# A change to a kernel

A Trainium2 kernel in raw Bass. Each change is traced through the code before it is run; then its result is given, and at the end why.

## The kernel

This version passes the check below. Parts that the changes do not touch are left out, as marked.

~~~python
import numpy as np
import concourse.bass as bass
from concourse import mybir
from contextlib import ExitStack
F32 = mybir.dt.float32
BF16 = mybir.dt.bfloat16
I32 = mybir.dt.int32
ALU = mybir.AluOpType
ACT = mybir.ActivationFunctionType
AX = mybir.AxisListType
LAYERS = [0, 1, 2, 3, 4, 5, 6, 7, 8, 9, 10, 11]
B, S, D = 8, 256, 128
P = 128
TB = S // P
NT = B * TB
XB = 2
SK, DK = 512, 96
KT = SK // P
LN_EPS = 1e-5
class Links:
    def __init__(self, eng, sem, base=0):
        self.eng, self.sem, self.base, self.n = eng, sem, base, 0
    def mark(self, ins):
        ins.then_inc(self.sem, 1)
        self.n += 1
    def wait(self):
        self.eng.wait_ge(self.sem, self.base + self.n)
    def __call__(self, ins):
        self.mark(ins)
        self.wait()
class Model:
    def __init__(self, nc, dram, out, ctx):
        self.nc, self.dram, self.out, self.ctx = nc, dram, out, ctx
# ... lines 34 to 36 left out
        self.ident = self.sb("ident", [P, P], F32)
        self.identb = self.sb("identb", [P, P], BF16)
        self.half = self.sb("minus_half", [P, 64], F32)
    def sb(self, name, shape, dt=F32):
        return self.ctx.enter_context(self.nc.sbuf_tensor(name, shape, dt))
def rows(ap):
    return ap.rearrange("(a d) -> a d", a=1)
# ... lines 44 to 46 left out
        _, _, sem = allocators(nc, es, "setup")
        pool_chain = sem("pool_chain")
# ... lines 49 to 74 left out
def wait(eng, sem, count):
    if not isinstance(count, int) or count > 0:
        eng.wait_ge(sem, count)
class Norm:
    def __init__(self, sb, tag="", n=TB):
        self.n = n
        self.stats = sb(f"stats{tag}", [P, n, 6])
        self.s, self.d, self.m2, self.q = (sb(f"{v}{tag}", [P, n]) for v in ("msum", "mdif", "m2", "msq"))
        self.mean, self.veps, self.rstd = (sb(f"{v}{tag}", [P, n]) for v in ("mean", "veps", "rstd"))
def dve_moments(nc, link, w, xs, width, eps):
    for t, x in enumerate(xs):
        link.mark(nc.vector.bn_stats(w.stats[:, t], x))
    link.wait()
    n = len(xs)
    me, mo, ve, vo = w.stats[:, 0:n, 1], w.stats[:, 0:n, 4], w.stats[:, 0:n, 2], w.stats[:, 0:n, 5]
    link.mark(nc.vector.tensor_tensor(w.s[:, 0:n], me, mo, ALU.add))
    link.mark(nc.vector.tensor_tensor(w.d[:, 0:n], me, mo, ALU.subtract))
    link(nc.vector.tensor_tensor(w.m2[:, 0:n], ve, vo, ALU.add))
    link.mark(nc.vector.tensor_scalar(w.mean[:, 0:n], w.s[:, 0:n], 0.5, None, ALU.mult))
    link.mark(nc.vector.tensor_tensor(w.q[:, 0:n], w.d[:, 0:n], w.d[:, 0:n], ALU.mult))
    link(nc.vector.tensor_scalar(w.m2[:, 0:n], w.m2[:, 0:n], 1.0 / width, eps, ALU.mult, ALU.add))
    return nc.vector.scalar_tensor_tensor(w.veps[:, 0:n], w.q[:, 0:n], 0.25, w.m2[:, 0:n], ALU.mult, ALU.add)
# ... lines 97 to 108 left out
def pool_rsqrt(nc, m, w, n=TB):
    return nc.gpsimd.tensor_tensor(w.rstd[:, 0:n], w.veps[:, 0:n], m.half[:, 0:n], ALU.pow)
# ... lines 111 to 116 left out
    def sem(name):
        sems.append(nc.alloc_semaphore(name=f"{pre}_{name}"))
        return sems[-1]
    sb = lambda name, shape, dt=F32: es.enter_context(nc.sbuf_tensor(f"{pre}_{name}", shape, dt))
    ps = lambda name, shape, dt=F32: es.enter_context(nc.psum_tensor(f"{pre}_{name}", shape, dt))
# ... lines 122 to 131 left out
    FIRST, LAST = -1, NN + 6
# ... lines 133 to 144 left out
        for half in range(2):
# ... lines 146 to 155 left out
        sb, ps, sem = allocators(nc, es, pre)
        wq, wk, wv = sb("wq", [P, H * DH]), sb("wk", [P, H * DH]), sb("wv", [P, H * DH])
        wo = sb("wo", [P, NP, D])
        if causal:
            bo, mask, maskb = sb("bo", [P, D]), sb("mask", [P, P]), sb("maskb", [P, P], BF16)
# ... lines 161 to 167 left out
        eps, veps, rstd = sb("eps", [P, TB]), sb("veps", [P, TB]), sb("rstd", [P, TB])
        h, hT = [sb(f"hn{i}", [P, TB, D]) for i in range(2)], [sb(f"hT{i}", [P, S]) for i in range(2)]
        qk = [sb(f"qk{i}", [P, NP, 2, S]) for i in range(2)]
        V = [sb(f"V{i}", [P, TB, H * DH]) for i in range(2)]
        mx, negm, ssum, inv = (sb(v, [P, 4, TB, 2]) for v in ("mx", "negm", "ssum", "inv"))
        rinv = [sb(f"rinv{i}", [P, TB, 2, DH]) for i in range(3)]
        pr = [sb(f"pr{i}", [P, 2, TB, S]) for i in range(3)]
        prT = [sb(f"prT{i}", [P, 2, 2 * S]) for i in range(2)]
        spread, aoT = [sb(f"spread{i}", [P, S]) for i in range(2)], [sb(f"aoT{i}", [P, NP, S]) for i in range(2)]
        psS = [ps(f"psS{i}", [P, TB, S]) for i in range(3)]
        psT = [ps(f"psT{i}", [P, 2 * S]) for i in range(2)]
        psOR = ps("psOR", [P, 2, S])
        psA = [ps(f"psA{i}", [P, 2, S]) for i in range(2)]
# ... lines 181 to 534 left out
def layer_attention_heads8(m, pre, wq, wk, wv, wo, bq, bk, bv, bo, keys, scale, from_ctx, head_major=False, clamp=None):
    nc = m.nc
    H, DH = 16, 8
    PARTS = 3
    PAIR = PARTS * PARTS * DH
    ROWS = PAIR + PARTS
    NKT = keys // P
    NU = NKT // 2
    HG, HW = 4, 32
    NG = H // HG
    CK = DK if from_ctx else D
    SPB = keys // 256
    HH = H // 2
    NREG = 1 + PARTS
    NB, NV, NC = (3, 3, 3) if from_ctx else (4, 6, 0)
# ... lines 550 to 552 left out
    NH = B * H
    LEAD, PREP, STAGE, EARLY, DVE_SPLITS = (HH + 6, 38, 7, 3, 2) if from_ctx else (HH + 10, 52, 9, 6, 3)
# ... lines 555 to 557 left out
    FIRST, LAST = -LEAD, NH + (16 if head_major else 10)
# ... lines 559 to 588 left out
    with ExitStack() as es:
        sb, ps, sem = allocators(nc, es, pre)
        wq_s, wk_s, wv_s, wo_s = sb("wq", [P, D]), sb("wk", [CK, D]), sb("wv", [CK, D]), sb("wo", [P, D])
        bq_s, bk_s = sb("bq", [P, 1]), sb("bk", [P, 1])
        bv_s, bo_s = sb("bv", [P, D]), sb("bo", [P, D])
        ctxT = sb("ctxT", [CK, NC, keys]) if from_ctx else None
        stats, moments_s = sb("stats", [P, TB, 6]), [sb(f"moments{i}", [P, TB, 2]) for i in range(2)]
        eps, veps, rstd = sb("eps", [P, TB]), sb("veps", [P, TB]), sb("rstd", [P, TB])
        h, hT = sb("h", [P, TB, D]), sb("hT", [P, S])
# ... lines 598 to 601 left out
        V = [sb(f"V{i}", [P, NKT, H, HW]) for i in range(NV)]
        ones = sb("ones", [PARTS * H, keys], BF16)
        mx = sb("mx", [P, 2, TB, H])
        negm, mp = sb("negm", [HH, S]), sb("mp", [HH, PARTS, S], BF16)
        PT = [sb(f"PT{i}", [P, NKT, S]) for i in range(NPT)]
        ot = [sb(f"ot{i}", [P, S]) for i in range(2)]
        rinv, ao, aoT = sb("rinv", [P, TB, 2 * HG]), sb("ao", [P, 2, TB, H, DH]), sb("aoT", [P, S])
        ao2 = sb("ao2", [P, NO, D]) if head_major else None
        psS = [ps(f"psS{i}", [P, 512]) for i in range(2)]
        psT = [ps(f"psT{i}", [P, 2, S]) for i in range(NPS)]
        psO, psOT, psM = ps("psO", [P, 2, S]), ps("psOT", [P, TB, 2 * HG, HW]), ps("psM", [P, 512])
        q_dram = nc.dram_tensor(f"{pre}_q_parts", (2, PARTS, DH, H, S), BF16, kind="Internal").ap()
# ... lines 614 to 624 left out
        ctx_loaded = [sem(f"ctx_loaded{i}") for i in range(NC)]
# ... lines 626 to 650 left out
            def load_ctx(b):
                await_job(sp, ("V", b - NC, 0))
                sp.dma_start(ctxT[:, b % NC], m.dram["ctx_768"][b]).then_inc(ctx_loaded[b % NC], 16)
# ... lines 654 to 781 left out
            def moments(b):
                wait(dve, var_ready, b)
                for t in range(TB):
                    link.mark(nc.vector.bn_stats(stats[:, t], m.x[:, b, t]))
                link.wait()
                wait(dve, h_ready, TB * (b - 1))
                for t in range(TB):
                    ins = nc.vector.bn_aggr(moments_s[b % 2][:, t], stats[:, t])
                    if t < TB - 1:
                        link.mark(ins)
                ins.then_inc(var_ready, 1)
# ... lines 793 to 828 left out
            def normalise(gg):
                b, half = gg // (NG // 2), gg % (NG // 2)
                dve.wait_ge(group_turned, 2 * (gg + 1))
                link(nc.vector.reciprocal(rinv[:], psOT[:, :, :, DH]))
                if half == 0 and b >= 2:
                    if head_major:
                        for i in range(NO):
                            dve.wait_ge(o_staged[i], 16 * TB * (b - 1))
                    else:
                        await_job(dve, ("A", b - 2, 0))
                nc.vector.tensor_tensor(ao[:, b % 2, :, half * 2 * HG:(half + 1) * 2 * HG, :], psOT[:, :, :, 0:DH],
                                        rinv[:][:, :, :, None].to_broadcast((P, TB, 2 * HG, DH)), ALU.mult).then_inc(ao_ready, 1)
# ... lines 841 to 873 left out
        def _(pe):
            def kv_source(b):
                return ctxT[:, b % NC] if from_ctx else hT[:]
            def run(job):
# ... lines 878 to 916 left out
                else:
                    for t in range(TO):
                        src = ao2[:, i] if head_major else ao[:, b % 2, t].rearrange("p h d -> p (h d)")
# ... lines 920 to 976 left out
        def _(act):
            if bq is not None:
                act.wait_ge(bias_scaled, 1)
            def read(job):
# ... lines 981 to 997 left out
                else:
                    whole, parts, width, staged, split_sem, high, bias, by = (
# ... lines 1000 to 1032 left out
def layer_fp4_mlp(m, pre):
    nc = m.nc
    d = m.dram
    BLK, FI = 16, 352
# ... lines 1037 to 1042 left out
    with ExitStack() as es:
        sb, ps, sem = allocators(nc, es, pre)
        WU, WD, WALL = 3 * D, 6 * D, 6 * D + FI
        w = Norm(sb, "", NT)
        nmr, warm = sb("nmr", [P, NT]), sb("warm", [P, 1])
# ... lines 1048 to 1051 left out
        hT, g = [sb(f"hT{i}", [P, S]) for i in range(2)], [sb(f"g{i}", [P, TB, FI]) for i in range(2)]
        fT = sb("fT", [P, 3, S])
        fl = lambda v: v.rearrange("p t d -> p (t d)")
        NB = {"w": WALL // BLK, "x": GT * D // BLK, "f": TB * FI // BLK}
        groups = {"w": 1, "x": XG, "f": B}
        scale = {k: tuple(sb(f"{v}_{k}", [P, groups[k], NB[k]]) for v in ("bmax", "bneg", "bdiv", "binv")) for k in groups}
# ... lines 1058 to 1065 left out
        psA, psG, psU, psF, psY = ps("psA", [P, 2, S]), ps("psG", [P, TB, 512]), ps("psU", [P, TB, 512]), ps("psF", [P, 2, 512]), ps("psY", [P, TB, D])
# ... lines 1067 to 1070 left out
        normed, sized, quantised = ({k: sem(f"{v}_{k}") for k in groups} for v in ("normed", "sized", "quantised"))
        block = es.enter_context(nc.Block())
        NLOAD = 7
# ... lines 1074 to 1086 left out
        def _(dve):
            link = Links(dve, dve_chain)
            def normalise(k, i):
                bmax, bneg, bdiv, binv = (v[:, i] for v in scale[k])
                a, n, _ = values(k, i)
                link(nc.vector.tensor_reduce(bmax, blocks(a), AX.X, ALU.max, apply_absolute_value=True))
                link.mark(nc.vector.tensor_scalar(bdiv, bmax, NUDGE / 6.0, 1e-12, ALU.mult, ALU.max))
                link(nc.vector.tensor_scalar(bneg, bmax, -1.0 / 6.0, -1e-12, ALU.mult, ALU.min))
                link(nc.vector.reciprocal(binv, bdiv))
                nc.vector.tensor_tensor(blocks(n), blocks(a), wide(k, binv), ALU.mult).then_inc(normed[k], 1)
# ... lines 1097 to 1109 left out
            xs = [m.x[:, i // TB, i % TB] for i in range(NT)]
# ... lines 1111 to 1136 left out
        def _(pe):
            def turn(b):
                pe.wait_ge(quantised["x"], b // GB + 1)
                wait(pe, hT_ready, b - 1)
                for t in range(TB):
                    ins = nc.tensor.transpose(psA[:, b % 2, t * P:(t + 1) * P], h[:, TB * b + t], m.ident[:])
                ins.then_inc(turned, 1)
# ... lines 1144 to 1227 left out
def layer_gated_recurrence(m, pre):
    nc = m.nc
    d = m.dram
    H, DH, CHUNK, FC = 16, 8, 64, 512
    NF = FC // P
# ... lines 1233 to 1236 left out
    GT, NG = 4, NT // 4
    GB, W = GT // TB, GT * P
    PROJ = 5
    Q, A, K, V, G = range(PROJ)
    COLUMN = {Q: 0, K: 1, V: 2, A: 3, G: 4}
    with ExitStack() as es:
        sb, ps, sem = allocators(nc, es, pre)
        wi, wo, wf, wp = sb("wi", [P, PROJ * D]), sb("wo", [P, D]), sb("wf", [P, FC]), sb("wp", [P, NF, D])
        n1, n2, two_c, eps_q, warm = (sb(v, [P, 1]) for v in ("n1", "n2", "two", "epsq", "warm"))
# ... lines 1246 to 1249 left out
        hT = [sb(f"hT{i}", [P, W]) for i in range(2)]
# ... lines 1251 to 1255 left out
        psA, psR, psQ = ps("psA", [P, 2, 512]), ps("psR", [P, 2, 512]), ps("psQ", [P, 512])
        psP = [ps(f"psP{i}", [P, 512]) for i in range(3)]
# ... lines 1258 to 1264 left out
        NLOAD = 6
# ... lines 1266 to 1268 left out
        def _(sp):
            col = lambda ap: ap.rearrange("(d a) -> d a", a=1)
# ... lines 1271 to 1275 left out
        def _(pool):
# ... lines 1277 to 1283 left out
            def x_root(i, part, tt):
                n = tt.stop - tt.start
                pool.wait_ge(x_moments, i + 1)
                nc.gpsimd.tensor_tensor(rr[:, part, tt], vv[:, part, tt], m.half[:, 0:n], ALU.pow).then_inc(x_rstd, 1)
# ... lines 1288 to 1315 left out
        def _(dve):
# ... lines 1317 to 1332 left out
            def scan(n):
                F, PR, ST = first[n % 2], pref[n % 2], st[n % 2]
# ... lines 1335 to 1398 left out
        def _(pe):
# ... lines 1400 to 1440 left out
            def turn(n):
                pe.wait_ge(h2_ready, GT * (n + 1))
                wait(pe, h2T_ready, n)
                for t in range(GT):
                    ins = nc.tensor.transpose(psA[:, 1, t * P:(t + 1) * P], h2[n % 2][:, t], m.ident[:])
                ins.then_inc(h2_turned, 1)
# ... lines 1447 to 1554 left out
def layer_sign_linear(m, pre):
    nc = m.nc
    LIMIT = 100.0
    NQ, QB = 4, B // 4
    QT = QB * TB
    ON_DVE = QT // 2
    with ExitStack() as es:
        sb, ps, sem = allocators(nc, es, pre)
        wT, scale, bias, ones = sb("wT", [P, D]), sb("scale", [P, D]), sb("bias", [1, D]), sb("ones", [1, P])
        stats, moments_s, eps = sb("stats", [P, QT, 6]), [sb(f"moments{i}", [P, QT, 2]) for i in range(2)], sb("eps", [P, QT])
        veps, rstd = sb("veps", [P, QT]), [sb(f"rstd{i}", [P, QT]) for i in range(2)]
        h, hT, y = sb("h", [P, NT, D]), [sb(f"hT{i}", [P, S]) for i in range(2)], [sb(f"y{i}", [P, TB, D]) for i in range(2)]
# ... lines 1567 to 1598 left out
        def _(dve):
# ... lines 1600 to 1612 left out
            def normalise(k):
                dve.wait_ge(rstd_ready, k + 1)
                for t in range(ON_DVE):
                    i = k * QT + t
                    nc.vector.tensor_scalar(h[:, i], x_tile(i), moments_s[k % 2][:, t, 0:1], rstd[k % 2][:, t:t + 1], ALU.subtract, ALU.mult).then_inc(h_dve, 1)
# ... lines 1618 to 1639 left out
        def _(pe):
            def turn(b):
                done = (b % QB + 1) * TB
                pe.wait_ge(h_dve, b // QB * ON_DVE + min(done, ON_DVE))
                wait(pe, h_pool, b // QB * (QT - ON_DVE) + max(done - ON_DVE, 0))
                wait(pe, hT_ready, b - 1)
                for t in range(TB):
                    ins = nc.tensor.transpose(psT[b % 2][:, t * P:(t + 1) * P], h[:, b * TB + t], m.ident[:])
                ins.then_inc(turned, 1)
# ... lines 1649 to 1669 left out
def layer_moe_top8(m, pre):
    nc = m.nc
    d = m.dram
    E, F = 64, 64
    TG = 4
    NG = NT // TG
    W = TG * P
    NP = E // 2
    STEPS = NP + 1
    LAG, NA = 17, 20
    CP, NCH = 4, 4
    CHUNKS = NP // CP
    N = NG * STEPS
    with ExitStack() as es:
        sb, ps, sem = allocators(nc, es, pre)
        wup, wdn = sb("wup", [P, E, F]), sb("wdn", [P, NP, D])
        sup, sdn, cen, ebias = sb("sup", [P, F]), sb("sdn", [F, D]), sb("cen", [P, E]), sb("ebias", [P, E])
        stats, moments, eps = sb("stats", [P, TG, 6]), sb("moments", [P, TG, 2]), sb("eps", [P, TG])
        veps, rstd = sb("veps", [P, TG]), sb("rstd", [P, TG])
        h, hT = sb("h", [P, TG, D]), [sb(f"hT{i}", [P, W]) for i in range(2)]
# ... lines 1690 to 1696 left out
        psM, psA, psC, psB = (ps(v, [P, W]) for v in ("psM", "psA", "psC", "psB"))
# ... lines 1698 to 1711 left out
        def _(sp):
# ... lines 1713 to 1722 left out
            for g in range(NG):
# ... lines 1724 to 1728 left out
                for i in range(CHUNKS):
                    c = g * CHUNKS + i
                    wait(sp, weighted, CP * (c - NCH + 1))
                    for e in range(2):
                        src = by_pair[e:e + 1, i * CP:(i + 1) * CP].to_broadcast((F, CP, W))
# ... lines 1734 to 1744 left out
        def _(dve):
# ... lines 1746 to 1758 left out
            def normalise(g):
                dve.wait_ge(rstd_ready, g + 1)
                wait(dve, h_turned, g)
                for t in range(TG):
                    nc.vector.tensor_scalar(h[:, t], x_tile(g * TG + t), moments[:, t, 0:1], rstd[:, t:t + 1], ALU.subtract, ALU.mult).then_inc(h_ready, 1)
# ... lines 1764 to 1820 left out
        def _(pe):
            def turn(g):
                pe.wait_ge(h_ready, TG * (g + 1))
                wait(pe, hT_ready, g)
                for t in range(TG):
                    ins = nc.tensor.transpose(psM[:, t * P:(t + 1) * P], h[:, t], m.ident[:])
                ins.then_inc(h_turned, 1)
# ... lines 1828 to 1891 left out
        def _(act):
# ... lines 1893 to 1909 left out
            def copy_out(g):
                act.wait_ge(down_done, STEPS * (g + 1))
                wait(act, y_turned, g)
                nc.scalar.copy(yT[:], psY[g % 2][:]).then_inc(yT_ready, 1)
# ... lines 1914 to 1930 left out
def layer_selected_experts(m, pre):
    nc = m.nc
    d = m.dram
    E, F, M = 8, 64, 256
# ... lines 1935 to 1938 left out
    with ExitStack() as es:
        sb, ps, sem = allocators(nc, es, pre)
# ... lines 1941 to 1953 left out
        h, hT = sb("h", [P, NT, D]), sb("hT", [P, NT, P])
# ... lines 1955 to 1962 left out
        psG, psC = ps("psG", [P, 512]), ps("psC", [P, 512])
# ... lines 1964 to 1972 left out
        col = lambda a: a.rearrange("(d a) -> d a", a=1)
        wide = lambda name, n: rows(d[f"{pre}_{name}"]).to_broadcast((P, n))
        loads = [(ib_row[:], wide("index_b", M)), (it_row[:], wide("index_t", M)),
# ... lines 1976 to 1987 left out
        NLOAD = 16 * len(loads)
# ... lines 1989 to 2003 left out
        def _(dve):
# ... lines 2005 to 2017 left out
            for b in range(B):
                dve.wait_ge(x12_ready, b + 1)
                nc.vector.tensor_tensor(x12[:, TB * b:TB * (b + 1)], psX[b % 2][:, 0:TB * 2 * F].rearrange("p (t f) -> p t f", t=TB),
                                        sb12[:, None, :].to_broadcast((P, TB, 2 * F)), ALU.add).then_inc(biased, 1)
            dve.wait_ge(gates_ready, 1)
            nc.vector.tensor_tensor(gl[:], psC[:, 0:MT * NEG].rearrange("p (t e) -> p t e", t=MT), bgate[:, None, :].to_broadcast((P, MT, NEG)), ALU.add).then_inc(logits_ready, 1)
# ... lines 2024 to 2028 left out
            dve_moments(nc, link, ws, [u[:, i] for i in range(NT)], F, LN_EPS).then_inc(var_ready, 1)
# ... lines 2030 to 2034 left out
            for i in range(NT):
                if i == 0:
                    link.wait()
                nc.vector.tensor_scalar(u[:, i], u[:, i], ws.mean[:, i:i + 1], ws.rstd[:, i:i + 1], ALU.subtract, ALU.mult).then_inc(z_ready, 1)
# ... lines 2039 to 2043 left out
            dve_moments(nc, link, we, [e1[:, n // E, n % E * F:(n % E + 1) * F] for n in range(MT * E)], F, LN_EPS).then_inc(var_ready, 1)
# ... lines 2045 to 2055 left out
            nc.vector.tensor_tensor(two[:], two[:], mx2[:, :, None].to_broadcast((P, MT, 2)), ALU.subtract).then_inc(two_ready, 1)
# ... lines 2057 to 2064 left out
            nc.vector.tensor_tensor(E1, E1, fl(oh[:])[:, :, None].to_broadcast(shape), ALU.mult).then_inc(ez_ready, 1)
            for t in range(MT):
                link.mark(nc.vector.tensor_scalar(spread[:, t], tok_row[:], id_col[:, t:t + 1], None, ALU.is_equal))
            for b in range(B):
                dve.wait_ge(shared_out, b + 1)
                nc.vector.tensor_tensor(so[:, TB * b:TB * (b + 1)], psX[b % 2][:, 0:TB * D].rearrange("p (t d) -> p t d", t=TB),
                                        sb3[:, None, :].to_broadcast((P, TB, D)), ALU.add).then_inc(so_ready, 1)
            dve.wait_ge(exp_ready, 1)
# ... lines 2073 to 2076 left out
            for t in range(MT):
                dve.wait_ge(eo_ready, MT)
                nc.vector.tensor_scalar(picked_out[:, t, 0:D], psC[:, 128 + t * D:128 + (t + 1) * D], two[:, t, 1:2], None, ALU.mult).then_inc(po_ready, 1)
# ... lines 2080 to 2092 left out
            for i in range(NT):
# ... lines 2094 to 2096 left out
                nc.vector.scalar_tensor_tensor(x, psE[b % 2][:, t * D:(t + 1) * D], rec[:, i:i + 1], x, ALU.mult, ALU.add).then_inc(x_done, 1)
        @block.tensor
        def _(pe):
            for b in range(B):
                pe.wait_ge(h_ready, TB * (b + 1))
                wait(pe, hT_ready, b - 1)
                for t in range(TB):
                    ins = nc.tensor.transpose(psT[b % 2][:, t * P:(t + 1) * P], h[:, TB * b + t], m.ident[:])
                ins.then_inc(turned, 1)
# ... lines 2106 to 2110 left out
                if b == 0:
                    pe.wait_ge(loaded, NLOAD)
                pe.wait_ge(hT_ready, b + 1)
# ... lines 2114 to 2125 left out
            for b in range(B):
                pe.wait_ge(z_ready, TB * (b + 1))
                pe.wait_ge(hT_ready, B)
# ... lines 2129 to 2140 left out
            for t in range(MT):
                for k in range(EB):
                    nc.tensor.transpose(psE[t][:, k * P:(k + 1) * P], e1[:, t, k * P:(k + 1) * P], m.ident[:])
                pe.wait_ge(shT_ready, B)
                nc.tensor.transpose(psT[t][0:E, 0:P], oh[:, t], m.ident[:]).then_inc(ez_turned, 1)
            pe.wait_ge(logits_ready, 1)
            for t in range(MT):
                pe.wait_ge(zT_ready, t + 1)
                for k in range(EB):
                    nc.tensor.matmul(psC[:, 128 + t * D:128 + (t + 1) * D], zT[:, k, t * P:(t + 1) * P], ew3[:, k], start=(k == 0), stop=False)
                nc.tensor.matmul(psC[:, 128 + t * D:128 + (t + 1) * D], ohT[:, t * P:(t + 1) * P], eb3[:], start=False, stop=True).then_inc(eo_ready, 1)
# ... lines 2152 to 2157 left out
            for b in range(B):
                wait(pe, x_done, TB * (b - 1))
# ... lines 2160 to 2165 left out
        def _(act):
            for b in range(B):
                act.wait_ge(turned, b + 1)
                nc.scalar.copy(hT[:, TB * b:TB * (b + 1)].rearrange("p t q -> p (t q)"), psT[b % 2][:, 0:S]).then_inc(hT_ready, 1)
            act.wait_ge(gathered, 1)
            nc.scalar.copy(xpT[:], psG[:, 0:M]).then_inc(xpT_ready, 1)
            for b in range(B):
                act.wait_ge(biased, b + 1)
                i = slice(TB * b, TB * (b + 1))
                nc.scalar.activation(u[:, i], x12[:, i, 0:F], ACT.Silu).then_inc(silu_ready, 1)
            for t in range(MT):
                act.wait_ge(e_biased, 2 * t + 1)
                nc.scalar.activation(e1[:, t], e1[:, t], ACT.Silu).then_inc(esilu_ready, 1)
            act.wait_ge(logits_ready, 1)
            nc.scalar.activation(sc[:], gl[:], ACT.Sigmoid).then_inc(sig_ready, 1)
            act.wait_ge(loaded, NLOAD)
            for b in range(B):
                act.wait_ge(z_turned, b + 1)
                nc.scalar.activation(shT[:, TB * b:TB * (b + 1)].rearrange("p t q -> p (t q)"), psT[b % 2][0:F, 0:S], ACT.Identity,
                                     bias=sbeta[:], scale=sg[:]).then_inc(shT_ready, 1)
            act.wait_ge(two_ready, 1)
            nc.scalar.activation(two[:], two[:], ACT.Exp).then_inc(exp_ready, 1)
            for t in range(MT):
                act.wait_ge(ez_turned, t + 1)
                nc.scalar.copy(zT[:, :, t * P:(t + 1) * P], psE[t][:].rearrange("p (k q) -> p k q", k=EB))
                nc.scalar.copy(ohT[:, t * P:(t + 1) * P], psT[t][0:E, 0:P]).then_inc(zT_ready, 1)
# ... lines 2192 to 2335 stand in the diff
                for k in range(KT):
                    ins = nc.tensor.transpose(psP[n % 2][:, k * P:(k + 1) * P], pr[n % 3][:, k * P:(k + 1) * P], m.ident[:])
# ... lines 2338 to 2397 stand in the diff
def l0_xattn(m):
    w = {v: f"L0_xattn_{v}" for v in ("Wq", "Wk", "Wv", "Wo", "bq", "bk", "bv", "bo")}
    layer_attention_heads8(m, "L0_xattn", w["Wq"], w["Wk"], w["Wv"], w["Wo"], w["bq"], w["bk"], w["bv"], w["bo"],
                           SK, 8 ** -0.5, True, clamp=1e4)
def l3_xattn(m):
    p = "L3_xattn_"
    layer_attention_heads8(m, "L3_xattn", p + "q_w", p + "v_w", p + "v_w", p + "o_w", p + "q_b", p + "v_b", p + "v_b", p + "o_b",
                           SK, 8 ** -0.5, True, head_major=True)
STACK = {8: lambda m: layer_selected_experts(m, "L2_ffn"), 6: lambda m: layer_attention_heads64(m, "L2_attn", True), 9: lambda m: layer_attention_heads64(m, "L3_attn", False),
         0: lambda m: layer_gated_recurrence(m, "L0_attn"), 2: lambda m: layer_moe_top8(m, "L0_ffn"), 4: lambda m: layer_attention_single(m, "L1_xattn", 0.25, False), 7: lambda m: layer_attention_single(m, "L2_xattn", float(D) ** -0.5, True),
         5: lambda m: layer_fp4_mlp(m, "L1_ffn"), 11: lambda m: layer_sign_linear(m, "L3_ffn"), 3: l1_attn, 1: l0_xattn, 10: l3_xattn}
HOST_TRANSPOSED = {"L3_ffn_weights", "L3_xattn_q_w", "L3_xattn_v_w", "L3_xattn_o_w", "L0_attn_in_proj_w",
                   "L0_attn_out_proj_w", "L0_attn_fc_w", "L0_attn_proj_w", "L0_ffn_centroids", "L2_ffn_sw1", "L2_ffn_sw2",
                   "L2_ffn_sw3", "L2_ffn_sg_w", "L2_ffn_eg_w", "L3_attn_w_down_q", "L3_attn_w_down_kv", "L3_attn_w_up_q",
                   "L3_attn_w_up_k", "L3_attn_w_up_v", "L3_attn_w_out"}
def build(nc, dram, out):
    with ExitStack() as ctx:
        m = Model(nc, dram, out, ctx)
# ... lines 2416 to 2420 left out
def rotary_tables(tokens, width):
    inv = 1.0 / 10000.0 ** (np.arange(0, width, 2, dtype=np.float32) / width)
    angle = np.outer(np.arange(tokens, dtype=np.float32), inv)
    pick = lambda v: np.concatenate([v, v], -1)[:, ::2]
    cos, sin = (np.repeat(pick(f(angle)).T, 2, axis=0).astype(np.float32) for f in (np.cos, np.sin))
    sign = np.where(np.arange(width) % 2 == 0, -1.0, 1.0).astype(np.float32)[:, None]
    return np.tile(cos, (2, 1)), np.tile(sin * sign, (2, 1))
def kernel(**inputs):
# ... lines 2429 to 2431 left out
    arrays, dram = {}, {}
    for name, value in inputs.items():
        a = np.asarray(value)
        if name in HOST_TRANSPOSED:
            a = a.T
        if name == "ctx_768":
            dram["ctx_rows"] = nc.dram_tensor("in_ctx_rows", a.shape, mybir.dt.from_np(a.dtype), kind="ExternalInput").ap()
            arrays["in_ctx_rows"] = np.ascontiguousarray(a)
        if name == "ctx_768" or name in ("L2_ffn_ew1", "L2_ffn_ew2", "L2_ffn_ew3"):
            a = a.transpose(0, 2, 1)
        a = np.ascontiguousarray(a)
        arrays[f"in_{name}"] = a
        dram[name] = nc.dram_tensor(f"in_{name}", a.shape, mybir.dt.from_np(a.dtype), kind="ExternalInput").ap()
    def extra(name, a):
        arrays[f"in_{name}"] = a = np.ascontiguousarray(a)
        dram[name] = nc.dram_tensor(f"in_{name}", a.shape, mybir.dt.from_np(a.dtype), kind="ExternalInput").ap()
# ... lines 2448 to 2453 stand in the diff
    out = nc.dram_tensor("out", (B, S, D), F32, kind="ExternalOutput").ap()
    build(nc, dram, out)
    return run(nc, [arrays], core_ids=[0]).results[0]["out"]
~~~

## The check

Each version is built for the chip and then run in the instruction-level simulator with its race detector on. The run must end, and the outputs must be finite and agree with the reference within bounds. A version can fail by a data race, a semaphore race, a deadlock, NaN or inf, wrong values, a read of memory that it has not written, or a refusal by the build. The simulator fills memory that was never written with NaN and refuses most reads of bytes that still belong to an earlier tile.

## Change 1, to the kernel above

~~~diff
--- before.py
+++ after.py
@@ -2192,144 +2192,214 @@
 def layer_attention_single(m, pre, scale, inner_norm):
     nc = m.nc
     d = m.dram
-    NC = B * KT
+    DA = DK + 1
+    LT, LV, LY = 2, 3, 4
+    FIRST, LAST = -3, NT + LY
+    turn_at, query_at, value_at = ([2 * b + o for b in range(B)] for o in (-3, -2, 2))
+    MU1, ADD = (1.0 + LN_EPS, LN_EPS * LN_EPS) if inner_norm else (1.0, LN_EPS)
     with ExitStack() as es:
         sb, ps, sem = allocators(nc, es, pre)
-        wq, wk, wv, wo = sb("wq", [P, D]), sb("wk", [DK, D]), sb("wv", [DK, D]), sb("wo", [P, D])
-        bq, bk = sb("bq", [P, 1]), sb("bk", [P, 1])
-        bv, bo = sb("bv", [P, D]), sb("bo", [P, D])
-        w, w1 = Norm(sb, "", NT), Norm(sb, "1", NT)
-        w2 = Norm(sb, "2", NC) if inner_norm else None
+        pack = sb("pack", [P, 2 * D + 2 * DA + 3])
+        wqT, wkT, bq, wvT, wo = (pack[:, a:a + n] for a, n in ((0, D), (D, DA), (D + DA, 1), (D + DA + 1, DA), (D + 2 * DA + 1, D)))
+        g1, b1 = (pack[:, a:a + 1] for a in (2 * D + 2 * DA + 1, 2 * D + 2 * DA + 2))
+        bo = sb("bo", [DA, D])
+        mq, nq, wvo = sb("mq", [P, DA]), sb("nq", [DA, 1]), sb("wvo", [DA, D])
+        warm = sb("warm", [P, 1])
+        xstats, xmom, xeps, xrstd = sb("xstats", [P, NT, 6]), sb("xmom", [P, NT, 2]), sb("xeps", [P, NT]), sb("xrstd", [P, NT])
         h = sb("h", [P, NT, D])
         hT = [sb(f"hT{i}", [P, S]) for i in range(2)]
-        ctx = sb("ctx", [P, B, KT, DK]) if inner_norm else None
-        ctxT = [sb(f"ctxT{i}", [DK, SK]) for i in range(2)]
-        g1, b1, g2, b2 = sb("g1", [P, 1]), sb("b1", [P, 1]), sb("g2", [DK, 1]), sb("b2", [DK, 1])
-        qT, kT, v = sb("qT", [P, B, S]), sb("kT", [P, B, SK]), sb("v", [P, B, KT, D])
+        NCT = 3
+        ctxT = [sb(f"ctxT{i}", [DA, SK]) for i in range(NCT)]
+        if inner_norm:
+            ctx = sb("ctx", [P, B, KT, DK])
+            cstats, cmom, ceps, crstd = sb("cstats", [P, B, KT, 6]), sb("cmom", [P, B, KT, 2]), sb("ceps", [P, B, KT]), sb("crstd", [P, B, KT])
+            g2, b2 = sb("g2", [DK, 1]), sb("b2", [DK, 1])
+        qT, v = [sb(f"qT{i}", [DA, S]) for i in range(2)], [sb(f"v{i}", [P, KT, D]) for i in range(2)]
         RING = 4
-        mx, negm, rsum, rinv = (sb(n, [P, RING]) for n in ("mx", "negm", "rsum", "rinv"))
+        negm, rsum, rinv = (sb(n, [P, RING]) for n in ("negm", "rsum", "rinv"))
         pr, prT = [sb(f"pr{i}", [P, SK]) for i in range(3)], [sb(f"prT{i}", [P, KT * P]) for i in range(2)]
-        oT, y = [sb(f"oT{i}", [P, P]) for i in range(2)], sb("y", [P, D])
-        psA, psS, psP, psO = ([ps(f"{n}{i}", [P, 512]) for i in range(2)] for n in ("psA", "psS", "psP", "psO"))
-        names = ("loaded", "ctx_loaded", "dve_chain", "bias_scaled", "moments", "rstd", "h_ready", "turned", "hT_ready", "q_ready", "qT_ready",
-                 "c_ready", "ctx_turned", "ctxT_ready", "k_ready", "kT_ready", "vp_ready", "v_ready", "s_ready", "negm_ready", "exp_ready",
-                 "p_turned", "prT_ready", "o_ready", "oT_ready", "y_ready", "y_read")
-        (loaded, ctx_loaded, dve_chain, bias_scaled, moments, rstd, h_ready, turned, hT_ready, q_ready, qT_ready,
-         c_ready, ctx_turned, ctxT_ready, k_ready, kT_ready, vp_ready, v_ready, s_ready, negm_ready, exp_ready,
-         p_turned, prT_ready, o_ready, oT_ready, y_ready, y_read) = (sem(n) for n in names)
+        psA, psC, psV, psO = (ps(n, [P, 512]) for n in ("psA", "psC", "psV", "psO"))
+        psS, psP = ([ps(f"{n}{i}", [P, 512]) for i in range(2)] for n in ("psS", "psP"))
+        names = ("packed", "small_loaded", "ctx_loaded", "ones_set", "pool_chain", "dve_chain", "products", "mq_ready", "wvo_ready",
+                 "x_moments", "x_rstd", "c_moments", "c_rstd", "first_h", "h_ready", "first_c", "c_ready", "turned", "hT_ready",
+                 "ctx_turned", "ctxT_ready", "q_ready", "qT_ready", "vp_ready", "v_ready", "s_ready", "negm_ready", "exp_ready",
+                 "p_turned", "prT_ready", "o_ready", "x_done")
+        (packed, small_loaded, ctx_loaded, ones_set, pool_chain, dve_chain, products, mq_ready, wvo_ready,
+         x_moments, x_rstd, c_moments, c_rstd, first_h, h_ready, first_c, c_ready, turned, hT_ready,
+         ctx_turned, ctxT_ready, q_ready, qT_ready, vp_ready, v_ready, s_ready, negm_ready, exp_ready,
+         p_turned, prT_ready, o_ready, x_done) = (sem(n) for n in names)
         block = es.enter_context(nc.Block())
-        NLOAD = 12 if inner_norm else 8
-        LT, LV, LY = 2, 3, 4
-        norms = (w, w1, w2) if inner_norm else (w,)
+        def x_tiles(b):
+            return range(TB * b, TB * (b + 1))
+        def normalise(eng, b, done):
+            for t in x_tiles(b):
+                eng.tensor_scalar(h[:, t], m.x[:, b, t % TB], xmom[:, t, 0:1], xrstd[:, t:t + 1], ALU.subtract, ALU.mult).then_inc(done, 1)
+        def normalise_ctx(eng, b, done):
+            for k in range(KT):
+                eng.tensor_scalar(ctx[:, b, k], ctx[:, b, k], cmom[:, b, k, 0:1], crstd[:, b, k:k + 1], ALU.subtract, ALU.mult).then_inc(done, 1)
         @block.sync
         def _(sp):
             col = lambda a: a.rearrange("(d a) -> d a", a=1)
-            loads = [(wq[:], d[f"{pre}_Wq"]), (wk[:], d[f"{pre}_Wk"]), (wv[:], d[f"{pre}_Wv"]), (wo[:], d[f"{pre}_Wo"]),
-                     (bq[:], col(d[f"{pre}_bq"])), (bk[:], col(d[f"{pre}_bk"])),
-                     (bv[:], rows(d[f"{pre}_bv"]).to_broadcast((P, D))), (bo[:], rows(d[f"{pre}_bo"]).to_broadcast((P, D)))]
+            def load_ctx(b):
+                if inner_norm:
+                    sp.dma_start(ctx[:, b], d["ctx_rows"][b].rearrange("(t p) c -> p t c", p=P)).then_inc(ctx_loaded, 16)
+                else:
+                    wait(sp, vp_ready, b - NCT + 1)
+                    sp.dma_start(ctxT[b % NCT][0:DK], d["ctx_768"][b]).then_inc(ctx_loaded, 16)
+                sp.wait_ge(ctx_loaded, 16 * (b + 1))
             if inner_norm:
-                loads += [(g1[:], col(d[f"{pre}_ln1_g"])), (b1[:], col(d[f"{pre}_ln1_b"])),
-                          (g2[:], col(d[f"{pre}_ln2_g"])), (b2[:], col(d[f"{pre}_ln2_b"]))]
-                for b in range(B):
-                    sp.dma_start(ctx[:, b], d["ctx_rows"][b].rearrange("(t p) c -> p t c", p=P)).then_inc(ctx_loaded, 16)
-            for dst, src in loads:
-                sp.dma_start(dst, src).then_inc(loaded, 16)
+                sp.dma_start(ctx[:, 0], d["ctx_rows"][0].rearrange("(t p) c -> p t c", p=P)).then_inc(ctx_loaded, 16)
+            sp.dma_start(pack[:], d[f"{pre}_pack"]).then_inc(packed, 16)
             if not inner_norm:
-                for b in range(B):
-                    wait(sp, vp_ready, b - 1)
-                    wait(sp, ctx_loaded, 16 * b)
-                    sp.dma_start(ctxT[b % 2][:], d["ctx_768"][b]).then_inc(ctx_loaded, 16)
+                sp.dma_start(ctxT[0][0:DK], d["ctx_768"][0]).then_inc(ctx_loaded, 16)
+            else:
+                sp.dma_start(g2[:], col(d[f"{pre}_ln2_g"])).then_inc(small_loaded, 16)
+                sp.dma_start(b2[:], col(d[f"{pre}_ln2_b"])).then_inc(small_loaded, 16)
+            sp.wait_ge(ones_set, 1)
+            sp.dma_start(bo[DK:DA], rows(d[f"{pre}_bo"])).then_inc(small_loaded, 16)
+            sp.wait_ge(ctx_loaded, 16)
+            for b in range(1, B):
+                load_ctx(b)
+        NSMALL = 3 if inner_norm else 1
         @block.gpsimd
         def _(pool):
-            for n, ww in enumerate(norms):
-                pool.wait_ge(moments, n + 1)
-                pool_rsqrt(nc, m, ww, ww.n).then_inc(rstd, 1)
+            link = Links(pool, pool_chain)
+            def x_root(b):
+                pool.wait_ge(x_moments, TB * (b + 1))
+                c = slice(TB * b, TB * (b + 1))
+                link(nc.gpsimd.tensor_scalar(xeps[:, c], xmom[:, c, 1], MU1, ADD, ALU.mult, ALU.add))
+                nc.gpsimd.tensor_tensor(xrstd[:, c], xeps[:, c], m.half[:, 0:TB], ALU.pow).then_inc(x_rstd, 1)
+            def c_root(b):
+                pool.wait_ge(c_moments, KT * (b + 1))
+                link(nc.gpsimd.tensor_scalar(ceps[:, b], cmom[:, b, :, 1], LN_EPS, None, ALU.add))
+                nc.gpsimd.tensor_tensor(crstd[:, b], ceps[:, b], m.half[:, 0:KT], ALU.pow).then_inc(c_rstd, 1)
+            nc.gpsimd.memset(bo[:], 0.0).then_inc(ones_set, 1)
+            x_root(0)
+            if inner_norm:
+                c_root(0)
+            pool.wait_ge(c_rstd if inner_norm else x_rstd, 1)
+            for t in ctxT:
+                link(nc.gpsimd.memset(t[DK:DA], 1.0))
+            nc.gpsimd.sem_inc(ones_set, 1)
+            for b in range(1, B):
+                x_root(b)
+                pool.wait_ge(x_rstd, b + 1)
+                normalise(nc.gpsimd, b, h_ready)
+                if inner_norm:
+                    c_root(b)
+                    pool.wait_ge(c_rstd, b + 1)
+                    normalise_ctx(nc.gpsimd, b, c_ready)
         @block.vector
         def _(dve):
             link = Links(dve, dve_chain)
-            def normed(dst, src, ww, t, done):
-                nc.vector.tensor_scalar(dst, src, ww.mean[:, t:t + 1], ww.rstd[:, t:t + 1], ALU.subtract, ALU.mult).then_inc(done, 1)
-            xs, hs = [m.x[:, i // TB, i % TB] for i in range(NT)], [h[:, i] for i in range(NT)]
-            dve_moments(nc, link, w, xs, D, LN_EPS).then_inc(moments, 1)
-            dve.wait_ge(rstd, 1)
-            if inner_norm:
-                for i in range(NT):
-                    normed(hs[i], xs[i], w, i, link.sem)
-                link.n += NT
+            def moments(b):
+                for t in x_tiles(b):
+                    link.mark(nc.vector.bn_stats(xstats[:, t], m.x[:, b, t % TB]))
                 link.wait()
-                dve_moments(nc, link, w1, hs, D, LN_EPS).then_inc(moments, 1)
-                dve.wait_ge(ctx_loaded, 16 * B)
-                cs = [ctx[:, i // KT, i % KT] for i in range(NC)]
-                dve_moments(nc, link, w2, cs, DK, LN_EPS).then_inc(moments, 1)
-                dve.wait_ge(rstd, 2)
-                for i in range(NT):
-                    normed(hs[i], hs[i], w1, i, h_ready)
-                dve.wait_ge(rstd, 3)
-                for i in range(NC):
-                    normed(cs[i], cs[i], w2, i, c_ready)
-            else:
-                for i in range(NT):
-                    normed(hs[i], xs[i], w, i, h_ready)
-            dve.wait_ge(loaded, 16 * NLOAD)
-            nc.vector.tensor_scalar(bq[:], bq[:], scale, None, ALU.mult).then_inc(bias_scaled, 1)
-            for b in range(B):
-                dve.wait_ge(vp_ready, b + 1)
-                nc.vector.tensor_tensor(v[:, b], psP[b % 2][:].rearrange("p (t d) -> p t d", t=KT), bv[:, None, :].to_broadcast((P, KT, D)), ALU.add).then_inc(v_ready, 1)
+                for t in x_tiles(b):
+                    nc.vector.bn_aggr(xmom[:, t], xstats[:, t]).then_inc(x_moments, 1)
+            def ctx_moments(b):
+                dve.wait_ge(ctx_loaded, 16 * (b + 1))
+                for k in range(KT):
+                    link.mark(nc.vector.bn_stats(cstats[:, b, k], ctx[:, b, k]))
+                link.wait()
+                for k in range(KT):
+                    nc.vector.bn_aggr(cmom[:, b, k], cstats[:, b, k]).then_inc(c_moments, 1)
             def maximum(n):
                 dve.wait_ge(s_ready, n + 1)
                 c = slice(n % RING, n % RING + 1)
                 wait(dve, exp_ready, n - RING + 1)
-                link(nc.vector.reduce_max(mx[:, c], psS[n % 2][:], AX.X))
-                nc.vector.tensor_scalar(negm[:, c], mx[:, c], -1.0, None, ALU.mult).then_inc(negm_ready, 1)
+                nc.vector.tensor_reduce(negm[:, c], psS[n % 2][:], AX.X, ALU.max, negate=True).then_inc(negm_ready, 1)
             def copy_turned(n):
                 dve.wait_ge(p_turned, n + 1)
                 wait(dve, o_ready, n - 1)
                 nc.vector.tensor_copy(prT[n % 2][:], psP[n % 2][:]).then_inc(prT_ready, 1)
             def update(n):
-                dve.wait_ge(y_ready, n + 1)
                 c = slice(n % RING, n % RING + 1)
+                dve.wait_ge(exp_ready, n + 1)
                 link(nc.vector.reciprocal(rinv[:, c], rsum[:, c]))
-                nc.vector.scalar_tensor_tensor(y[:], psA[n % 2][:, 0:D], rinv[:, c], bo[:], ALU.mult, ALU.add).then_inc(y_read, 1)
-                dve.wait_ge(y_read, n + 1)
-                link(nc.vector.tensor_tensor(xs[n], xs[n], y[:], ALU.add))
-            for n in range(NT + LY):
+                dve.wait_ge(o_ready, n + 1)
+                x, o = m.x[:, n // TB, n % TB], psO[:, n % 2 * S:n % 2 * S + D]
+                nc.vector.scalar_tensor_tensor(x, o, rinv[:, c], x, ALU.mult, ALU.add).then_inc(x_done, 1)
+            moments(0)
+            if inner_norm:
+                ctx_moments(0)
+            dve.wait_ge(x_rstd, 1)
+            normalise(nc.vector, 0, first_h)
+            dve.wait_ge(products, 2)
+            dve.wait_ge(small_loaded, 16 * NSMALL)
+            nc.vector.tensor_tensor(wvo[:], psO[0:DA, S:S + D], bo[:], ALU.add).then_inc(wvo_ready, 1)
+            if inner_norm:
+                dve.wait_ge(c_rstd, 1)
+                normalise_ctx(nc.vector, 0, first_c)
+            for b in range(1, 3):
+                moments(b)
+                if inner_norm:
+                    ctx_moments(b)
+            for n in range(LAST):
                 if n < NT:
                     maximum(n)
                 if 0 <= n - LT < NT:
                     copy_turned(n - LT)
                 if 0 <= n - LY:
                     update(n - LY)
+                b = n // 2 + 3
+                if b < B:
+                    if n % 2 == 0:
+                        moments(b)
+                    elif inner_norm:
+                        ctx_moments(b)
         @block.tensor
         def _(pe):
-            pe.wait_ge(loaded, 16 * NLOAD)
-            for b in range(B):
-                i = b % 2
-                pe.wait_ge(h_ready, TB * (b + 1))
-                wait(pe, qT_ready, b - 1)
-                for t in range(TB):
-                    ins = nc.tensor.transpose(psA[i][:, t * P:(t + 1) * P], h[:, TB * b + t], m.ident[:])
+            pe.wait_ge(packed, 16)
+            nc.tensor.matmul(psO[:, 0:DA], wqT, wkT, start=True, stop=True)
+            nc.tensor.matmul(psO[0:DA, D:D + 1], wkT, bq, start=True, stop=True).then_inc(products, 1)
+            nc.tensor.matmul(psO[0:DA, S:S + D], wvT, wo, start=True, stop=True).then_inc(products, 1)
+            def turn(b):
+                if b == 0:
+                    pe.wait_ge(first_h, TB)
+                else:
+                    pe.wait_ge(h_ready, TB * b)
+                wait(pe, hT_ready, b)
+                for t in x_tiles(b):
+                    ins = nc.tensor.transpose(psA[:, t % TB * P:(t % TB + 1) * P], h[:, t], m.ident[:])
                 ins.then_inc(turned, 1)
                 if inner_norm:
-                    pe.wait_ge(c_ready, KT * (b + 1))
-                    wait(pe, ctxT_ready, b - 1)
-                    for t in range(KT):
-                        ins = nc.tensor.transpose(psO[i][0:DK, t * P:(t + 1) * P], ctx[:, b, t], m.ident[:])
+                    if b == 0:
+                        pe.wait_ge(first_c, KT)
+                    else:
+                        pe.wait_ge(c_ready, KT * b)
+                    wait(pe, ctxT_ready, b)
+                    for k in range(KT):
+                        ins = nc.tensor.transpose(psC[0:DK, k * P:(k + 1) * P], ctx[:, b, k], m.ident[:])
                     ins.then_inc(ctx_turned, 1)
+            def query(b):
+                if b == 0:
+                    pe.wait_ge(mq_ready, 2)
                 pe.wait_ge(hT_ready, b + 1)
-                nc.tensor.matmul(psA[i][:, S:2 * S], wq[:], hT[i][:], start=True, stop=True).then_inc(q_ready, 1)
+                wait(pe, qT_ready, b)
+                nc.tensor.matmul(psA[0:DA, S:2 * S], mq[:], hT[b % 2][:], start=True, stop=True).then_inc(q_ready, 1)
+            def await_ctxT(b):
                 if inner_norm:
                     pe.wait_ge(ctxT_ready, b + 1)
                 else:
                     pe.wait_ge(ctx_loaded, 16 * (b + 1))
-                wait(pe, kT_ready, b - 1)
-                nc.tensor.matmul(psS[i][:], wk[:], ctxT[i][:], start=True, stop=True).then_inc(k_ready, 1)
-                wait(pe, v_ready, b - 1)
-                for t in range(KT):
-                    ins = nc.tensor.matmul(psP[i][:, t * P:(t + 1) * P], ctxT[i][:, t * P:(t + 1) * P], wv[:], start=True, stop=True)
+            def value(b):
+                if b == 0:
+                    pe.wait_ge(wvo_ready, 1)
+                wait(pe, v_ready, b)
+                for k in range(KT):
+                    ins = nc.tensor.matmul(psV[:, k * P:(k + 1) * P], ctxT[b % NCT][:, k * P:(k + 1) * P], wvo[:], start=True, stop=True)
                 ins.then_inc(vp_ready, 1)
             def scores(n):
+                b, t = n // TB, n % TB
+                if t == 0:
+                    if b == 0:
+                        pe.wait_ge(ones_set, 2)
+                    pe.wait_ge(qT_ready, b + 1)
+                    await_ctxT(b)
                 wait(pe, exp_ready, n - 1)
-                nc.tensor.matmul(psS[n % 2][:], qT[:, n // TB, n % TB * P:(n % TB + 1) * P], kT[:, n // TB], start=True, stop=True).then_inc(s_ready, 1)
+                nc.tensor.matmul(psS[n % 2][:], qT[b % 2][:, t * P:(t + 1) * P], ctxT[b % NCT][:], start=True, stop=True).then_inc(s_ready, 1)
             def turn_probs(n):
                 pe.wait_ge(exp_ready, n + 1)
                 wait(pe, prT_ready, n - 1)
@@ -2338,60 +2408,67 @@
                 ins.then_inc(p_turned, 1)
             def values(n):
                 pe.wait_ge(prT_ready, n + 1)
-                wait(pe, oT_ready, n - 1)
+                if n % TB == 0:
+                    pe.wait_ge(v_ready, n // TB + 1)
+                wait(pe, x_done, n - 1)
                 for k in range(KT):
-                    ins = nc.tensor.matmul(psO[n % 2][:, 0:P], v[:, n // TB, k], prT[n % 2][:, k * P:(k + 1) * P], start=(k == 0), stop=(k == KT - 1))
+                    ins = nc.tensor.matmul(psO[:, n % 2 * S:n % 2 * S + D], prT[n % 2][:, k * P:(k + 1) * P], v[n // TB % 2][:, k], start=(k == 0), stop=(k == KT - 1))
                 ins.then_inc(o_ready, 1)
-            def project_out(n):
-                pe.wait_ge(oT_ready, n + 1)
-                wait(pe, y_read, n - 1)
-                nc.tensor.matmul(psA[n % 2][:, 0:D], oT[n % 2][:], wo[:], start=True, stop=True).then_inc(y_ready, 1)
-            pe.wait_ge(qT_ready, B)
-            pe.wait_ge(kT_ready, B)
-            pe.wait_ge(v_ready, B)
-            for n in range(NT + LY):
-                if n < NT:
+            for n in range(FIRST, LAST):
+                if 0 <= n < NT:
                     scores(n)
+                if n in query_at:
+                    query(query_at.index(n))
+                if n in turn_at:
+                    turn(turn_at.index(n))
                 if 0 <= n - LT < NT:
                     turn_probs(n - LT)
+                if n in value_at:
+                    value(value_at.index(n))
                 if 0 <= n - LV < NT:
                     values(n - LV)
-                if 0 <= n - LY:
-                    project_out(n - LY)
         @block.scalar
         def _(act):
-            act.wait_ge(loaded, 16 * NLOAD)
-            act.wait_ge(bias_scaled, 1)
-            for b in range(B):
-                i = b % 2
+            nc.scalar.activation(warm[:], m.half[:, 0:1], ACT.Exp)
+            act.wait_ge(products, 1)
+            nc.scalar.mul(mq[:], psO[:, 0:DA], scale).then_inc(mq_ready, 1)
+            nc.scalar.mul(nq[:], psO[0:DA, D:D + 1], scale).then_inc(mq_ready, 1)
+            act.wait_ge(mq_ready, 2)
+            def read_turned(b):
                 act.wait_ge(turned, b + 1)
                 wait(act, q_ready, b - 1)
                 if inner_norm:
-                    nc.scalar.activation(hT[i][:], psA[i][:, 0:S], ACT.Identity, bias=b1[:], scale=g1[:]).then_inc(hT_ready, 1)
+                    nc.scalar.activation(hT[b % 2][:], psA[:, 0:S], ACT.Identity, bias=b1, scale=g1).then_inc(hT_ready, 1)
+                    if b == 0:
+                        act.wait_ge(small_loaded, 16 * NSMALL)
                     act.wait_ge(ctx_turned, b + 1)
-                    wait(act, vp_ready, b - 1)
-                    nc.scalar.activation(ctxT[i][:], psO[i][0:DK], ACT.Identity, bias=b2[:], scale=g2[:]).then_inc(ctxT_ready, 1)
+                    wait(act, vp_ready, b - NCT + 1)
+                    nc.scalar.activation(ctxT[b % NCT][0:DK], psC[0:DK], ACT.Identity, bias=b2[:], scale=g2[:]).then_inc(ctxT_ready, 1)
                 else:
-                    nc.scalar.copy(hT[i][:], psA[i][:, 0:S]).then_inc(hT_ready, 1)
+                    nc.scalar.copy(hT[b % 2][:], psA[:, 0:S]).then_inc(hT_ready, 1)
+            def read_query(b):
                 act.wait_ge(q_ready, b + 1)
-                nc.scalar.activation(qT[:, b], psA[i][:, S:2 * S], ACT.Identity, bias=bq[:], scale=scale).then_inc(qT_ready, 1)
-                act.wait_ge(k_ready, b + 1)
-                nc.scalar.activation(kT[:, b], psS[i][:], ACT.Identity, bias=bk[:]).then_inc(kT_ready, 1)
+                wait(act, s_ready, TB * (b - 1))
+                nc.scalar.activation(qT[b % 2][:], psA[0:DA, S:2 * S], ACT.Identity, bias=nq[:]).then_inc(qT_ready, 1)
+            def read_value(b):
+                act.wait_ge(vp_ready, b + 1)
+                wait(act, o_ready, TB * (b - 1))
+                nc.scalar.copy(v[b % 2][:], psV[:].rearrange("p (t d) -> p t d", t=KT)).then_inc(v_ready, 1)
             def exponential(n):
                 act.wait_ge(negm_ready, n + 1)
                 wait(act, p_turned, n - 2)
-                wait(act, y_read, n - RING + 1)
+                wait(act, x_done, n - RING + 1)
                 nc.scalar.activation(pr[n % 3][:], psS[n % 2][:], ACT.Exp, bias=negm[:, n % RING:n % RING + 1],
                                      accum_out=rsum[:, n % RING:n % RING + 1]).then_inc(exp_ready, 1)
-            def copy_out(n):
-                act.wait_ge(o_ready, n + 1)
-                wait(act, y_ready, n - 1)
-                nc.scalar.copy(oT[n % 2][:], psO[n % 2][:, 0:P]).then_inc(oT_ready, 1)
-            for n in range(NT + LV):
-                if n < NT:
+            for n in range(FIRST, NT + LV):
+                if n in query_at:
+                    read_query(query_at.index(n))
+                if 0 <= n < NT:
                     exponential(n)
-                if 0 <= n - LV:
-                    copy_out(n - LV)
+                if n in turn_at:
+                    read_turned(turn_at.index(n))
+                if n in value_at:
+                    read_value(value_at.index(n))
 def l1_attn(m):
     layer_attention_heads8(m, "L1_attn", "L1_attn_Wq", "L1_attn_Wk", "L1_attn_Wk", "L1_attn_Wo", None, None, None,
                            "L1_attn_bo", S, float(D) ** -0.5, False)
@@ -2448,6 +2525,12 @@
     for v in "qk":
         a = arrays[f"in_L3_attn_w_up_{v}"]
         extra(f"up_{v}_swapped", a.reshape(a.shape[0], -1, 2)[:, :, ::-1].reshape(a.shape))
+    for pre, gains in (("L1_xattn", ()), ("L2_xattn", ("ln1_g", "ln1_b"))):
+        part = lambda v: np.asarray(inputs[f"{pre}_{v}"])
+        column = lambda v: part(v)[:, None]
+        with_bias = lambda w, bias: np.concatenate([part(w), part(bias)[None]], 0).T
+        blank = [np.zeros((D, 2), np.float32)] if not gains else [column(v) for v in gains]
+        extra(f"{pre}_pack", np.concatenate([part("Wq").T, with_bias("Wk", "bk"), column("bq"), with_bias("Wv", "bv"), part("Wo")] + blank, 1))
     cos, sin = rotary_tables(S, 64)
     extra("rope_cos", cos)
     extra("rope_sin", sin)
~~~

### Trace

1. Hunks in order.
- `layer_attention_single` constants: `DA` = 97, `LT, LV, LY` = 2, 3, 4, `turn_at`/`query_at`/`value_at`, `MU1, ADD`.
- Buffers: `pack` [128,453]; `mq`, `nq`, `wvo`, `bo`; `ctxT` ring 3; `qT`, `v` ring 2. PSUM: psA, psC, psV, psO, two psS, two psP.
- Sync queue: `packed`, `small_loaded`, `ctx_loaded`.
- Pool: roots, ones rows, normalising for b >= 1.
- DVE: moments, `wvo`, `maximum`, `update`.
- PE: three products, turn/query/value/scores/values.
- ACT: `mq`, `nq`, `read_*`, `exponential`.
- Host: `{pre}_pack`.

2. Pack layout. The widths are 128 + 97 + 1 + 97 + 128 + 2 = 453, and `2 * D + 2 * DA + 3` = 453. Offsets: wqT 0, wkT 128, bq 225, wvT 226, wo 323, g1 451, b1 452. The host concatenation has that order, with two zero columns for L1.

3. Is the algebra the same? `matmul(psO[:, 0:DA], wqT, wkT)` gives Wq·[Wk;bk]ᵀ, [128,97]. `mq.T @ hT` plus `nq` = [Wk;bk]·bq is the query carried into context space. Its product with `ctxT` extended by a row of ones is the old score, and `scale` sits on both parts. `wvo` = [Wv;bv]·Wo plus `bo` in row 96. Softmax weights sum to one after `rinv`, so `bo` enters once. For the double norm, v/(v+e)+e multiplied by (v+e) is v(1+e)+e², which is `MU1, ADD`. Values agree up to fp32 rounding.

4. Startup ownership. `memset(bo[:], 0.0)` raises `ones_set` to 1; SP waits for it before the `bo[DK:DA]` DMA. DVE waits `16 * NSMALL`: 48 or 16, the full total, so no partial count can mislead. Row 96 of each `ctxT` is written by a linked memset, then `sem_inc(ones_set, 1)` gives 2, and scores(0) waits 2. Context DMA and ACT write rows 0..95 only, so these are disjoint. Can the sem_inc meet SP's wait for 1 early? The bo memset is ahead of the linked memsets in Pool's FIFO, and `link` waits for those before the sem_inc.

5. `ctx_loaded`: each transfer is waited on before the next (`sp.wait_ge(ctx_loaded, 16)`, then `16 * (b + 1)`), so increments of two DMAs never mix.

6. Norms. Pool b=1 waits x_moments >= 4, writes `xrstd[:, 2:4]`, waits x_rstd >= 2, then writes h[2], h[3], raising `h_ready` to 2; turn(1) waits `TB * b` = 2. Batch 0 goes through DVE and `first_h`. The context side is alike: `first_c` 4, then `c_ready` 4b. DVE reads xrstd only after `x_rstd` 1. Later `update` writes m.x: its chain o_ready, scores, qT, hT, turned, h_ready puts Pool's read first.

7. Rings.
- hT: `wait(act, q_ready, b - 1)` frees slot b-2.
- qT: `s_ready, TB * (b - 1)` covers both tiles of b-2.
- ctxT: `vp_ready, b - NCT + 1` covers value(b-3), issued at n=2b-4, after scores 2b-6 and 2b-5. The Trainium skill's TensorE page says matmuls complete in program order, so scores have finished reading too.
- v: `o_ready, TB * (b - 1)`. psV: `v_ready, b`. prT: `o_ready, n - 1`. psP: `prT_ready, n - 1`.
- pr ring 3: `p_turned, n - 2`. negm ring 4: `exp_ready, n - RING + 1`. rsum ring 4: `x_done, n - RING + 1`.
- psS: `exp_ready, n - 1`; exponential(n-2) follows maximum(n-2) through `negm_ready`.

8. psO bytes. `mq` reads columns 0..96, `nq` column 128, `wvo` 256..383. values(0) overwrites 0..127 after `mq_ready` 2; values(1) overwrites 256.. after `wvo_ready`, waited in value(0) at n=2. Later `x_done, n - 1` frees the half of n-2. No bytes collide.

9. Does anything wait in a circle? n=-3: turn(0) needs first_h and first_c. DVE reaches these after `products` 2, issued earlier by PE, and small_loaded. n=-2: query(0). n=-1: turn(1) needs moments(1), placed before DVE's loop. n=0: scores(0), query(1); ACT reads the query, then exponentiates. Middle, n=9: scores(9), turn(6) needs moments(6) from DVE n=6 and ctx_moments(6) from n=7; turn_probs(7), values(6). exponential(9) needs x_done 6, update(5) at DVE n=9, after copy_turned(7); that needs turn_probs(7), which turn(6) precedes, and turn(6) needs hT_ready 6 from ACT n=7. Open. Last: value(7) at n=16, values(15) at n=18, update(15) at n=19; the ranges reach 18 on ACT and 19 on PE and DVE.

10. Banks. Eight tensors of 2 KiB fill eight. Question: do two engines meet in one bank? values(n+1) needs `x_done` n only, so PE may write one half of psO while update(n) reads the other. ACT reads `mq` after `products` 1 with the third product still open, and turn(1) may write psA[:, 0:256] while read_query(0) reads the upper half. The Trainium skill's PSUM page calls simultaneous access in one bank and quadrant an error on silicon even for disjoint columns, so these pairs stay unordered at bank level. Whether the race detector works at bank or byte grain is not shown. The FP4 layer's printed `psA` [P,2,S] is one bank, and its `wait(pe, hT_ready, b - 1)` allows the same half-and-half pattern; this only bears on likelihood, since the intervening lines are left out. Every pair has disjoint bytes.

11. Operands. `scalar_tensor_tensor` has one PSUM tensor; the `wvo` add has one. Pool touches SBUF only. `tensor_reduce(..., negate=True)` and `sem_inc` are builder names on which the Trainium skill does not say; nothing printed contradicts them. Row 96 starts on a quadrant boundary.

12. Weighing. Waits, rings, algebra and counts all close. The riskiest access is the two-half use of psO; `wait(pe, x_done, n - 1)` closes it by bytes, not by bank. A pass is the likelier forecast, with a bank-level race the chief alternative.

Verdict before the run: it passes the check (chance of passing: 71 in 100).

### Result

The version failed with a data race.

~~~text
PsumBankConflict: PSUM bank conflict (core 0): Activation READ(L1_xattn_psO) and the earlier PE WRITE(L1_xattn_psO) both use PSUM bank 3, partitions 0-31, and nothing orders them: the earlier instruction is PE instruction #2931 and engine Activation is only synchronized with PE instructions through #2930.
Prior Instruction I-11285 :  PE Matmult out=[dt.float32@L1_xattn_psO_set+256:[[512, 97], [1, 128]]] in=[dt.float32@L1_xattn_pack_set+323:[[453, 128], [1, 128]], dt.float32@L1_xattn_pack_set+226:[[453, 128], [1, 97]]] start_tensor_calc=True stop_tensor_calc=True tile_size=(128, 128) tile_position=(0, 0)  update:S[L1_xattn_products]++1
Current Instruction I-11628 : ACT Activation wait:S[L1_xattn_products]>=1 out=[dt.float32@L1_xattn_mq_set:[[97, 128], [1, 97]]] in=[dt.float32@L1_xattn_psO_set:[[512, 128], [1, 97]], 0, 0.25, 0] func=ActivationFunctionType.Identity  update:S[L1_xattn_mq_ready]++1
~~~

## Trying a fix

Step 10 found it: Activation's read of `psO` for `mq` waits only for `products` 1, while PE #2931, the third product at column 256, raises 2. Bank ordering is also needed for DVE's `wvo` read, `values` against `update`, and `turn` against `read_query`.

~~~diff
--- before.py
+++ after.py
@@ -2328,4 +2328,5 @@
             normalise(nc.vector, 0, first_h)
             dve.wait_ge(products, 2)
+            dve.wait_ge(mq_ready, 2)
             dve.wait_ge(small_loaded, 16 * NSMALL)
             nc.vector.tensor_tensor(wvo[:], psO[0:DA, S:S + D], bo[:], ALU.add).then_inc(wvo_ready, 1)
@@ -2362,4 +2363,5 @@
                     pe.wait_ge(h_ready, TB * b)
                 wait(pe, hT_ready, b)
+                wait(pe, qT_ready, b)
                 for t in x_tiles(b):
                     ins = nc.tensor.transpose(psA[:, t % TB * P:(t % TB + 1) * P], h[:, t], m.ident[:])
@@ -2411,5 +2413,5 @@
                 if n % TB == 0:
                     pe.wait_ge(v_ready, n // TB + 1)
-                wait(pe, x_done, n - 1)
+                wait(pe, x_done, n)
                 for k in range(KT):
                     ins = nc.tensor.matmul(psO[:, n % 2 * S:n % 2 * S + D], prT[n % 2][:, k * P:(k + 1) * P], v[n // TB % 2][:, k], start=(k == 0), stop=(k == KT - 1))
@@ -2431,5 +2433,5 @@
         def _(act):
             nc.scalar.activation(warm[:], m.half[:, 0:1], ACT.Exp)
-            act.wait_ge(products, 1)
+            act.wait_ge(products, 2)
             nc.scalar.mul(mq[:], psO[:, 0:DA], scale).then_inc(mq_ready, 1)
             nc.scalar.mul(nq[:], psO[0:DA, D:D + 1], scale).then_inc(mq_ready, 1)
~~~

The three products, the two ACT reads and the DVE read now follow one another. `values(n)` follows `update(n - 1)`, whose DVE step needs PE only through `turn_probs(n + 1)`, issued earlier. `turn(b)` follows `read_query(b - 1)`, whose query and scores are issued earlier too. No circle appears. The remaining risk is a wrong value or a race that the stop hid; both are less likely than a pass. Chance of passing: 85 in 100.

The patched version passed the check.

The pass confirms that ordering these accesses satisfies the check; no hunk ran alone, so the need for the `mq_ready`, `qT_ready` and `x_done` waits rests on the code, and the patched version was not run on a chip. The patch cures the fault. It gives up the overlap of ACT's first read with the third product, of ACT's reads with the `wvo` add, of `values(n)` with `update(n - 1)`, and of `turn(b)` with `read_query(b - 1)`.

## Why change 1 failed

The deciding rule is on the Trainium skill's PSUM page: two engines on one bank and quadrant must be ordered, whatever the columns, reads against reads included. Before the change there were no products. `psO[n % 2]` gave neighbouring tiles separate banks, and `turn`'s and `query`'s work for neighbouring batches lay in two `psA` banks.

A chip would be harmed whenever the accesses overlap: the page reports PSUM_COLLISION and mostly wrong data for a ScalarE read against a TensorE write at disjoint columns. Whether they overlap in this kernel was not measured.

The trace in hindsight. Step 10 named the exact pair and the page's rule. It then treated the checker's grain as open and leaned on "Every pair has disjoint bytes". Step 8's "No bytes collide" and step 12's "closes it by bytes, not by bank" rest on the same test. Step 12's "Waits, rings, algebra and counts all close" is false: the waits left these pairs open at bank level. Step 10's FP4 parallel was no support: the kernel with that layer passes this same check, so lines left out likely order those halves. `psO` in `ps(n, [P, 512])`, the wait for 1 and the rule that step 10 quoted sufficed.

Step 10's other pairs are real too: `values` against `update`, and `turn(1)` against `read_query(0)`. The patched version orders both, with `wait(pe, x_done, n)` and `wait(pe, qT_ready, b)`.

No step set ACT's `mq` and `nq` reads against DVE's `wvo` read, which waited for `products, 2`: nothing ordered these reads of one bank. In the patched version DVE also waits for `mq_ready, 2`.

Step 9 is wrong on one point that did not decide the run: DVE raises `first_h` before its wait for `products, 2`; only `first_c` comes after it.

To carry over. When a change packs several matmul results into one PSUM bank, check that each reader's wait covers every earlier TensorE write to that bank and quadrant, and that no later write or other engine's read there is left unordered. Disjoint columns keep the bytes apart but do not remove a conflict over the bank.
